# A change to a kernel

A Trainium2 kernel in raw Bass. Each change is traced through the code before it is run; then its result is given, and at the end why.

## The inputs

From the reference program:

~~~python
kernel_name = 'mk_conv_preact_d4_conv_nchw64_r2_9d4c15'
~~~

The reference program's inputs, by name, type and shape:

~~~text
x: float32 [2, 32, 64, 64]
L0_conv_conv_w: float32 [32, 32, 3, 3]
L0_conv_off_w: float32 [18, 32, 3, 3]
L0_conv_off_b: float32 [18]
L0_conv_mask_w: float32 [9, 32, 3, 3]
L0_conv_mask_b: float32 [9]
L0_conv_gamma: float32 [32]
L0_conv_beta: float32 [32]
L1_conv_weight: float32 [32, 32, 1, 1]
L1_conv_alpha_x: float32 []
L1_conv_alpha_w: float32 []
L2_conv_offset_w: float32 [18, 32, 3, 3]
L2_conv_offset_b: float32 [18]
L2_conv_deform_w: float32 [32, 32, 3, 3]
L2_conv_deform_b: float32 [32]
L3_conv_w1: float32 [32, 32]
L3_conv_b1: float32 [32]
L3_conv_w2: float32 [32, 32]
L3_conv_b2: float32 [32]
L3_conv_w3: float32 [32, 32]
L3_conv_b3: float32 [32]
~~~

## The kernel

This version passes the check below. Parts that the changes do not touch are left out, as marked.

~~~python
import concourse.bass as bass
from concourse import mybir
from contextlib import ExitStack
F32 = mybir.dt.float32
BF16 = mybir.dt.bfloat16
I32 = mybir.dt.int32
U32 = mybir.dt.uint32
ALU = mybir.AluOpType
ACT = mybir.ActivationFunctionType
AXIS_X = mybir.AxisListType.X
B, C, H, W = 2, 32, 64, 64
N = H * W
TAPS = 9
P = 128
TILES = N // P
GRID = H + 1
QPIX = -(-GRID * GRID // P) * P
QTILES = QPIX // P
BLK = 512
NBLK = N // BLK
CORNERS = 4
OFFS = 3 * TAPS
BN_EPS = 1e-5
GN_EPS = 1e-5
POOL_CONSTS = 10 + 12
DEFORMS = 2
SPLITS = 3
PAIRS = TILES // 2
KEY_PAIRS = TILES // 2
FIRST_MERGED = 6
MERGED = (PAIRS - FIRST_MERGED) // 2
CHUNKS = [2] * 8 + [3] * 4 + [2] * 2 + [0] * 2
MERGED_CHUNKS = [2, 2, 3, 3, 1, 2, 3, 3, 1, 2, 3, 3, 2, 2, 0, 0]
SUM_AT = [1, 2, 3, 4, 5, 6, 7]
MERGED_SUM_AT = [2, 3, 6, 7, 10, 11, 14]
SCORES, SUMS, FREE, SAMPLES = 0, 4, 5, 7
def build(nc, x, off_w, off_b, conv_w, gamma, beta, l1_w, l1_ax, l1_aw, off2_w, off2_b, conv2_w, conv2_b,
          w12, b12, w3, b3, out):
    ctx = ExitStack()
    with ctx:
        def sb(name, shape, dt=F32):
            return ctx.enter_context(nc.sbuf_tensor(name, shape, dt))
        def sem(name):
            return ctx.enter_context(nc.semaphore(name))
        quad_table = [[nc.dram_tensor(f"quad_table_{d}_{b}", [QPIX, CORNERS * C], F32, kind="Internal").ap()
                       for b in range(B)] for d in range(DEFORMS)]
        xs = sb("x_state", [C, B, N])
        y_all = sb("y_or_attention", [P, B * N])
        ys = y_all[0:C, :].rearrange("p (b n) -> p b n", b=B)
        att = y_all[:, :].bitcast(BF16).rearrange("p (s n) -> p s n", s=4)
        qa, ka, qb, kb = (att[:, s, :] for s in range(4))
        quads = sb("quads", [P, B, QPIX])
        arena = sb("quad_rows_or_splits", [P, 6144])
        quad_rows = arena[:, 0:QTILES * P].rearrange("p (t e) -> p t e", t=QTILES)
        parts = arena[0:2 * C, :].bitcast(BF16).rearrange("p (s n) -> p s n", s=SPLITS)
        g2 = sb("normed", [2 * C, N])
        scratch = sb("scratch", [P, 4096])
        probs = sb("probs", [P, 2, 2 * BLK])
        gathered = sb("gathered", [P, 2, TAPS * CORNERS * C])
        weighted = sb("weighted", [P, CORNERS * TAPS * C])
        sampled = sb("sampled", [P, 2, TAPS * C])
        vals = sb("vals", [3 * C, 2, 3 * P])
        corner_w = sb("corner_w", [P, B * TILES, TAPS * CORNERS])
        index_f = sb("index_f", [P, B * TILES + 2, TAPS])
        index_u = sb("index_u", [P, 2, TAPS], U32)
        base = sb("base", [P, TILES, TAPS, 2])
        ident = sb("ident", [P, P])
        ident_h = sb("ident_h", [P, P], BF16)
# ... lines 69 to 87 left out
        psum = ctx.enter_context(nc.psum_tensor("psum", [P, 8, BLK], F32))
        def part(n, width, dt=F32):
            a = scratch[:, n:n + width]
            return a if dt == F32 else a.bitcast(dt)
        CO = TILES * TAPS * 2
        offs = part(0, TILES * OFFS)
        flat_offs = part(864, 2 * BLK).rearrange("p (h n) -> p h n", h=2)
        pos = part(864, CO)
# ... lines 96 to 104 left out
        pool_consts = sem("pool_consts"); ident_made = sem("ident_made"); bias_spread = sem("bias_spread")
# ... lines 106 to 109 left out
        rows_turned = sem("rows_turned"); rows_copied = sem("rows_copied")
        rows_stored = [[sem(f"rows_stored_{d}_{b}") for b in range(B)] for d in range(DEFORMS)]
        mask_ready = sem("mask_ready"); index_ready = sem("index_ready")
        gathers = [sem(f"gathers_{u}") for u in range(2)]
        tile_steps = sem("tile_steps"); samples = sem("samples_ready"); turned = sem("samples_turned")
        vals_ready = sem("vals_ready"); outs = sem("outs_done"); outs_read = sem("outs_read")
        bn_out = sem("bn_out")
# ... lines 117 to 127 left out
        SHIFTS = [(sy, sx, [(dy, dx) for dy in range(2) for dx in range(2)
                            if (dy == 1 or sy == 0) and (dx == 1 or sx == 0)]) for sy in range(2) for sx in range(2)]
        N_CONST = 16 * (9 * DEFORMS + 14)
        CHUNK_N = TILES // NBLK * NBLK
        NM_STEPS, SUM_STEPS = 5, 7
        def lin(n, scale=1, off=0):
            var, step, start = n
            if isinstance(var, int):
                return (var * step + start) * scale + off
            return var * (step * scale) + (start * scale + off)
        def wait(eng, semaphore, value):
            if not isinstance(value, int) or value > 0:
                eng.wait_ge(semaphore, value)
        def norm_at(stage, b):
            return [(0, 0), (0, 1), (0, B), (1, 0), (2, 0), (1, 1), (2, 1), (3, 0), (3, 1)].index((stage, b))
        def phase(d, b):
            return B * d + b
        def pair_of(i, step=1, start=0):
            return (i, step, start)
        def tile_no(d, b, pair, u):
            var, step, start = pair
            return (var, 2 * step, 2 * start + TILES * phase(d, b) + u)
        def merged_pair(j, t):
            var, step, start = j
            return (var, 2 * step, 2 * start + FIRST_MERGED + t // 2), t % 2
        def quad_write(op, q, d, b, on_scalar=False):
            dy, dx = q // 2, q % 2
            dst = quads[C * q:C * q + C, b, 0:GRID * GRID].rearrange("p (y x) -> p y x", x=GRID)
            dst = dst[:, 1 - dy:1 - dy + H, 1 - dx:1 - dx + W]
            src = xs[:, b, :].rearrange("p (y x) -> p y x", x=W)
            n = norm_at(2 * d, b)
            if on_scalar:
                return op(dst, src, ACT.Identity, scale=norm[:, n, 0:1], bias=norm[:, n, 1:2])
            return op(dst, src, norm[:, n, 0:1], norm[:, n, 1:2], ALU.mult, ALU.add)
        def signs(b):
            return y_all[C * 2:C * 3, b * N:(b + 1) * N]
        @block.sync
        def _(sp):
            for b in range(B):
                sp.dma_start(xs[:, b, :], x[b].rearrange("c h w -> c (h w)")).then_inc(x_loaded[b], 16)
            sp.wait_ge(pool_consts, 2)
            for d, w in enumerate((off_w, off2_w)):
                for s, (sy, sx, cover) in enumerate(SHIFTS):
                    for dy, dx in cover:
                        q = 2 * dy + dx
                        sp.dma_start(off_w_sb[d][C * q:C * q + C, s, 0:OFFS - TAPS * d],
                                     w[sy + dy, sx + dx]).then_inc(consts_loaded, 16)
            sp.dma_start(off_b_row[:, 0, :], off_b).then_inc(consts_loaded, 16)
            sp.dma_start(off_b_row[:, 1, 0:2 * TAPS], off2_b).then_inc(consts_loaded, 16)
            for d, w in enumerate((conv_w, conv2_w)):
                sp.dma_start(conv_w_sb[d][:, :, :], w.rearrange("g p o -> p g o")).then_inc(consts_loaded, 16)
            for j, v in enumerate((gamma, beta, conv2_b)):
                sp.dma_start(col[:, j:j + 1], v).then_inc(consts_loaded, 16)
            for j, v in enumerate((l1_ax, l1_aw)):
                sp.dma_start(alpha[:, j:j + 1], v.to_broadcast([C, 1])).then_inc(consts_loaded, 16)
            sp.dma_start(l1_tmp[:, 0, :], l1_w).then_inc(consts_loaded, 16)
            sp.dma_start(w12_sb[0:C, :], w12).then_inc(consts_loaded, 16)
            sp.dma_start(w12_sb[C:C + 1, :], b12).then_inc(consts_loaded, 16)
            sp.dma_start(w3_sb[0:C, 0:C], w3).then_inc(consts_loaded, 16)
            sp.dma_start(w3_sb[C:C + 1, 0:C], b3).then_inc(consts_loaded, 16)
            for d in range(DEFORMS):
                for b in range(B):
                    for g0, g1 in ((0, 3), (3, 6), (6, 9)):
                        t0, t1 = 4 * g0, min(4 * g1, QTILES)
                        sp.wait_ge(rows_copied, 9 * phase(d, b) + g1)
                        sp.dma_start(quad_table[d][b].rearrange("(t p) e -> p t e", p=P)[:, t0:t1, :],
                                     quad_rows[:, t0:t1, :]).then_inc(rows_stored[d][b], 16)
            for b in range(B):
                sp.wait_ge(f_parts, b + 1)
                if b:
                    sp.wait_ge(summed, KEY_PAIRS * NBLK * b)
                hi, mid, lo = (parts[:, s, :] for s in range(SPLITS))
                for dst, at, src in ((qa, 0, hi), (qa, 1, hi), (qa, 2, mid), (qa, 3, mid), (qb, 0, hi), (qb, 1, lo)):
                    sp.dma_start(dst[C * at:C * at + C, :], src[0:C, :]).then_inc(spread[b], 16)
                for dst, at, src in ((ka, 0, hi), (ka, 1, mid), (ka, 2, hi), (ka, 3, mid), (kb, 0, lo), (kb, 1, hi)):
                    sp.dma_start(dst[C * at:C * at + C, :], src[C:2 * C, :]).then_inc(spread[b], 16)
                sp.wait_ge(x_final, NBLK * (b + 1))
                sp.dma_start(out[b].rearrange("c h w -> c (h w)"), xs[:, b, :]).then_inc(out_stored, 16)
            sp.wait_ge(out_stored, 16 * B)
        @block.gpsimd
        def _(pool):
            made = [0]
            def const(ins):
                made[0] += 1
                ins.then_inc(pool_consts, 1)
                pool.wait_ge(pool_consts, made[0])
            for d in range(DEFORMS):
                const(pool.memset(off_w_sb[d][:, :, :], 0.0))
            for b in range(B):
                const(pool.memset(quads[:, b, :], 0.0))
            const(pool.memset(eps[:, :], GN_EPS))
            const(pool.memset(ident[:, :], 0.0))
            pool.affine_select(out=ident[:, :], in_=ident[:, :], compare_op=ALU.not_equal, fill=1.0, base=0,
                               pattern=[[-1, P]], channel_multiplier=1).then_inc(ident_made, 1)
            pool.wait_ge(ident_made, 1)
            pool.tensor_copy(ident_h[:, :], ident[:, :]).then_inc(ident_made, 1)
            pool.wait_ge(ident_made, 2)
            const(pool.memset(ones[:, :], 1.0))
            const(pool.memset(w3_sb[0:C, C:2 * C], 0.0))
            const(pool.memset(w3_sb[C:C + 1, C:2 * C], 1.0))
            const(pool.memset(index_f[:, :, :], 0.0))
            for h in range(2):
                rows = slice(64 * h, 64 * h + 64)
                for ky in range(3):
                    const(pool.iota(base[rows, :, 3 * ky:3 * ky + 3, 0], [[2, TILES], [0, 3]], base=h + ky,
                                    channel_multiplier=0, allow_small_or_imprecise_dtypes=True))
                    const(pool.iota(base[rows, :, 3 * ky:3 * ky + 3, 1], [[0, TILES], [1, 3]], base=0,
                                    channel_multiplier=1, allow_small_or_imprecise_dtypes=True))
            assert made[0] == POOL_CONSTS
            for d in range(DEFORMS):
                pool.wait_ge(norm_ready, norm_at(2 * d, 0) + 1)
                quad_write(pool.tensor_scalar, 3, d, 0).then_inc(quads_ready, 1)
                def gather(b, u):
                    for k in range(TAPS):
                        pool.indirect_dma_start(
                            out=gathered[:, u, k * CORNERS * C:(k + 1) * CORNERS * C], out_offset=None,
                            in_=quad_table[d][b],
                            in_offset=bass.IndirectOffsetOnAxis(ap=index_u[:, u, k:k + 1], axis=0),
                        ).then_inc(gathers[u], 16)
                for b in range(B):
                    pool.wait_ge(rows_stored[d][b], 48)
                    if b == 0:
                        pool.wait_ge(index_ready, d + 1)
                        gather(b, 0)
                        gather(b, 1)
                    with pool.Fori(1 if b == 0 else 0, PAIRS) as i:
                        for u in range(2):
                            pool.wait_ge(samples, lin(tile_no(d, b, pair_of(i), u), 1, -1))
                            pool.nop(nofuse=True)
                            gather(b, u)
        @block.vector
        def _(v):
            count = [0]
            def step(ins):
                count[0] += 1
                ins.then_inc(dve, 1)
                v.wait_ge(dve, count[0])
            def normalise(n, tensor, gammas=None):
                for j, piece in enumerate(tensor):
                    last = v.bn_stats(stats[:, j, :], piece)
# ... lines 268 to 281 left out
            def pieces(t, b):
                return [t[:, b, BLK * j:BLK * j + BLK] for j in range(NBLK)]
            def two_quads(d, b):
                normalise(norm_at(2 * d, b), pieces(xs, b))
                for q in range(2):
                    quad_write(v.tensor_scalar, q, d, b).then_inc(quads_ready, 1)
            def offsets_of(d):
                width = OFFS - TAPS * d
                return offs[:, 0:TILES * width].rearrange("p (t c) -> p t c", c=width), width
            def corners(d, b):
                o, width = offsets_of(d)
                for h in range(2):
                    v.wait_ge(convs_turned, 2 * phase(d, b) + h + 1)
                    for g in range(4):
                        t = 16 * h + 4 * g
                        last = v.tensor_tensor(
                            o[:, t:t + 4, :],
                            psum[:, FREE + h, :].rearrange("p (t g c) -> p g t c", g=4, c=C)[:, g, :, 0:width],
                            off_b_all[:, d, None, 0:width].to_broadcast([P, 4, width]), ALU.add)
                last.then_inc(offs_ready, 1)
                v.wait_ge(offs_ready, phase(d, b) + 1)
                p4 = pos.rearrange("p (t k) -> p t k", t=TILES)
                step(v.tensor_tensor(p4, o[:, :, 0:2 * TAPS], base[:, :, :, :].rearrange("p t k c -> p t (k c)"), ALU.add))
                step(v.tensor_scalar(pos, pos, 0.0, float(H + 1), ALU.max, ALU.min))
                step(v.tensor_copy(floor_i, pos))
                step(v.tensor_copy(floor_f, floor_i))
                step(v.tensor_tensor(above, floor_f, pos, ALU.is_gt))
                step(v.tensor_tensor(floor_f, floor_f, above, ALU.subtract))
                step(v.tensor_scalar(floor_f, floor_f, float(H), None, ALU.min))
            def indices(d, b):
                o, width = offsets_of(d)
                fr = frac[:, :, :, :, :].rearrange("p t k c w -> p (t k c) w")
                step(v.tensor_tensor(fr[:, :, 1], pos, floor_f, ALU.subtract))
                step(v.tensor_scalar(fr[:, :, 0], fr[:, :, 1], -1.0, 1.0, ALU.mult, ALU.add))
                tk = frac[:, :, :, :, :].rearrange("p t k c w -> p (t k) c w")
                if d == 0:
                    v.wait_ge(mask_ready, b + 1)
                    step(v.tensor_tensor(frac[:, :, :, 0, :], frac[:, :, :, 0, :],
                                         o[:, :, 2 * TAPS:, None].to_broadcast([P, TILES, TAPS, 2]), ALU.mult))
                mine = slice(TILES * b, TILES * b + TILES)
                cw = corner_w[:, mine, :].rearrange("p t (k y x) -> p (t k) y x", k=TAPS, y=2)
                for dx in range(2):
                    v.tensor_tensor(cw[:, :, :, dx], tk[:, :, 0, :],
                                    tk[:, :, 1, dx:dx + 1].to_broadcast([P, TILES * TAPS, 2]),
                                    ALU.mult)
                ff = floor_f.rearrange("p (t k c) -> p t k c", t=TILES, c=2)
                v.scalar_tensor_tensor(index_f[:, mine, :], ff[:, :, :, 0], float(GRID), ff[:, :, :, 1],
                                       ALU.mult, ALU.add).then_inc(indexed, 1)
                v.wait_ge(indexed, phase(d, b) + 1)
                if b == 0:
                    v.tensor_copy(index_u[:, :, :], index_f[:, 0:2, :]).then_inc(index_ready, 1)
            def weight_corners(d, b, pair, u):
                n = tile_no(d, b, pair, u)
                var, stp, start = pair
                v.wait_ge(gathers[u], lin((var, stp, start + PAIRS * phase(d, b)), 16 * TAPS, 16 * TAPS))
                nxt = lin((var, 2 * stp, 2 * start + TILES * b + u + 2))
                own = lin((var, 2 * stp, 2 * start + TILES * b + u))
                if isinstance(nxt, int):
                    rows, cols = slice(nxt, nxt + 1), slice(own, own + 1)
                else:
                    rows, cols = bass.ds(nxt, 1), bass.ds(own, 1)
                v.tensor_copy(index_u[:, u, :], index_f[:, rows, :].rearrange("p a k -> p (a k)"))
                wait(v, samples, lin(n))
                v.tensor_tensor(
                    weighted[:, :].rearrange("p (q k c) -> p k q c", q=CORNERS, c=C),
                    gathered[:, u, :].rearrange("p (k q c) -> p k q c", k=TAPS, q=CORNERS),
                    corner_w[:, cols, :].rearrange("p a (k q) -> p (a k) q", q=CORNERS)
                    [:, :, :, None].to_broadcast([P, TAPS, CORNERS, C]), ALU.mult).then_inc(tile_steps, 1)
            def sum_corners(d, b, pair, u):
                n = tile_no(d, b, pair, u)
                v.wait_ge(tile_steps, lin(n, 2, 1))
                half = 2 * TAPS * C
                v.tensor_tensor(weighted[:, 0:half], weighted[:, 0:half], weighted[:, half:2 * half], ALU.add)\
                    .then_inc(tile_steps, 1)
                v.wait_ge(tile_steps, lin(n, 2, 2))
                wait(v, turned, lin(n, 1, -1))
                v.tensor_tensor(sampled[:, u, :], weighted[:, 0:half // 2], weighted[:, half // 2:half], ALU.add)\
                    .then_inc(samples, 1)
            def finish(pair, u):
                v.wait_ge(outs, lin(tile_no(1, 1, pair, u), 1, 1))
                var, stp, start = pair
                at = lin((var, 2 * stp, 2 * start + u), P)
                here = slice(at, at + P) if isinstance(at, int) else bass.ds(at, P)
                v.scalar_tensor_tensor(xs[:, 1, here], psum[0:C, SAMPLES, 3 * P:4 * P], col[:, 2:3], xs[:, 1, here],
                                       ALU.add, ALU.add).then_inc(outs_read, 1)
            def do_pair(d, b, pair):
                for u in range(2):
                    weight_corners(d, b, pair, u)
                    sum_corners(d, b, pair, u)
                    if (d, b) == (1, 1):
                        finish(pair, u)
            def pairs(d, b, beside):
                for i in range(len(beside)):
                    do_pair(d, b, pair_of(i))
                    for work in beside[i]:
                        work()
                if (d, b) != (1, 1):
                    with v.Fori(len(beside), PAIRS) as i:
                        do_pair(d, b, pair_of(i))
# ... lines 381 to 509 left out
            v.wait_ge(x_loaded[0], 16)
            v.wait_ge(pool_consts, POOL_CONSTS)
            two_quads(0, 0)
            corners(0, 0)
            indices(0, 0)
            v.wait_ge(x_loaded[1], 16)
            pairs(0, 0, [[lambda: two_quads(0, 1)], [], [], [lambda: corners(0, 1)], [lambda: indices(0, 1)]])
            pairs(0, 1, [])
            v.wait_ge(outs_read, TILES * B)
            normalise(norm_at(0, B), pieces(ys, 0) + pieces(ys, 1), (col[:, 0:1], col[:, 1:2]))
            v.wait_ge(l1w_tanh, 1)
# ... lines 521 to 547 left out
            attention(1)
        @block.scalar
        def _(act):
            act.wait_ge(pool_consts, 5)
            def deviation(n):
                act.wait_ge(var_ready, n + 1)
                act.activation(mv[:, n, 2:3], mv[:, n, 1:2], ACT.Sqrt, bias=eps[:, :]).then_inc(dev_ready, 1)
            def other_quads(d, b):
                n = norm_at(2 * d, b)
                deviation(n)
                act.wait_ge(norm_ready, n + 1)
                for q in (2, 3) if b else (2,):
                    quad_write(act.activation, q, d, b, on_scalar=True).then_inc(quads_ready, 1)
            def copy_offsets(d, b):
                ph = phase(d, b)
                wait(act, indexed, ph)
                for h in range(2):
                    act.wait_ge(convs, 2 * ph + h + 1)
                    act.activation(flat_offs[:, h, :], psum[:, FREE + h, :], ACT.Identity).then_inc(convs_copied, 1)
            def masks(b):
                act.wait_ge(offs_ready, b + 1)
                o = offs[:, 0:TILES * OFFS].rearrange("p (t c) -> p t c", c=OFFS)[:, :, 2 * TAPS:]
                act.activation(o, o, ACT.Sigmoid).then_inc(mask_ready, 1)
            def rows(d, b):
                ph = phase(d, b)
                if ph:
                    act.wait_ge(rows_stored[(ph - 1) // B][(ph - 1) % B], 48)
                for g in range(9):
                    act.wait_ge(rows_turned, 9 * ph + g + 1)
                    m = min(4, QTILES - 4 * g)
                    act.activation(quad_rows[:, 4 * g:4 * g + m, :].rearrange("p t e -> p (t e)"),
                                   psum[:, SCORES + (9 * ph + g) % 2, 0:m * P], ACT.Identity).then_inc(rows_copied, 1)
            def tile(d, b, pair, u):
                n = tile_no(d, b, pair, u)
                act.wait_ge(turned, lin(n, 1, 1))
                act.activation(vals[:, u, :], psum[0:3 * C, SAMPLES, 0:3 * P], ACT.Identity).then_inc(vals_ready, 1)
            def finish(d, b, pair, u):
                n = tile_no(d, b, pair, u)
                act.wait_ge(outs, lin(n, 1, 1))
                var, stp, start = pair
                at = lin((var, 2 * stp, 2 * start + u), P)
                here = slice(at, at + P) if isinstance(at, int) else bass.ds(at, P)
                bias = {} if d == 0 else {"bias": col[:, 2:3]}
                act.activation(ys[:, b, here], psum[0:C, SAMPLES, 3 * P:4 * P], ACT.Identity, **bias)\
                    .then_inc(outs_read, 1)
            def do_pair(d, b, pair):
                for u in range(2):
                    tile(d, b, pair, u)
                    if (d, b) != (1, 1):
                        finish(d, b, pair, u)
            def pairs(d, b, beside):
                for i in range(len(beside)):
                    do_pair(d, b, pair_of(i))
                    for work in beside[i]:
                        work()
                if (d, b) != (1, 1):
                    act.preload_act_table(ACT.Identity)
                    with act.Fori(len(beside), PAIRS) as i:
                        do_pair(d, b, pair_of(i))
            def l1_tanh_and_sign(b):
                act.wait_ge(l1_g, b + 1)
                if b:
                    act.wait_ge(l1_signs, b)
# ... lines 611 to 653 left out
            copy_offsets(0, 0)
            masks(0)
            rows(0, 0)
            pairs(0, 0, [[lambda: other_quads(0, 1)], [lambda: copy_offsets(0, 1)], [], [lambda: masks(1), lambda: rows(0, 1)], []])
            pairs(0, 1, [])
            n = norm_at(0, B)
            deviation(n)
            act.activation(l1_tmp[:, 1, :], l1_tmp[:, 0, :], ACT.Tanh, scale=alpha[:, 1:2])
# ... lines 662 to 679 left out
        def _(pe):
            pe.wait_ge(consts_loaded, N_CONST)
            pe.wait_ge(pool_consts, POOL_CONSTS)
            pe.wait_ge(ident_made, 2)
            pe.matmul(psum[:, SAMPLES, 0:OFFS + 2 * TAPS], ones[0:1, :],
                      off_b_row[:, :, :].rearrange("p d c -> p (d c)")[:, 0:OFFS + 2 * TAPS],
                      start=True, stop=True).then_inc(bias_spread, 1)
            def offsets(d, b):
                ph = phase(d, b)
                pe.wait_ge(quads_ready, 4 * (ph + 1))
                wait(pe, offs_ready, ph)
                grid = quads[:, b, 0:GRID * GRID].rearrange("p (y x) -> p y x", x=GRID)
                for h in range(2):
                    for s, (sy, sx, _) in enumerate(SHIFTS):
                        for g in range(4):
                            y = 8 * (4 * h + g) + sy
                            last = pe.matmul(psum[C * g:C * g + C, FREE + h, :].rearrange("p (y x) -> p y x", x=W),
                                             off_w_sb[d][:, s, :], grid[:, y:y + 8, sx:sx + W],
                                             start=s == 0, stop=s == 3)
                    last.then_inc(convs, 1)
            def turn_offsets(d, b):
                for h in range(2):
                    pe.wait_ge(convs_copied, 2 * phase(d, b) + h + 1)
                    for t in range(4):
                        last = pe.transpose(psum[:, FREE + h, P * t:P * t + P], flat_offs[:, h, P * t:P * t + P],
                                            ident[:, :])
                    last.then_inc(convs_turned, 1)
            def rows(d, b):
                ph = phase(d, b)
                for g in range(9):
                    wait(pe, rows_copied, 9 * ph + g - 1)
                    for t in range(4 * g, min(4 * g + 4, QTILES)):
                        last = pe.transpose(psum[:, SCORES + (9 * ph + g) % 2, P * (t - 4 * g):P * (t - 4 * g) + P],
                                            quads[:, b, P * t:P * t + P], ident[:, :])
                    last.then_inc(rows_turned, 1)
            def turn(d, b, pair, u):
                n = tile_no(d, b, pair, u)
                pe.wait_ge(samples, lin(n, 1, 1))
# ... lines 718 to 729 left out
            def do_pair(d, b, pair):
                for u in range(2):
                    turn(d, b, pair, u)
                    convolve(d, b, pair, u)
            def pairs(d, b, beside):
                for i in range(len(beside)):
                    do_pair(d, b, pair_of(i))
                    for work in beside[i]:
                        work()
                if (d, b) != (1, 1):
                    with pe.Fori(len(beside), PAIRS) as i:
                        do_pair(d, b, pair_of(i))
# ... lines 742 to 837 left out
            offsets(0, 0)
            turn_offsets(0, 0)
            rows(0, 0)
            pairs(0, 0, [[], [lambda: offsets(0, 1)], [lambda: turn_offsets(0, 1)], [lambda: rows(0, 1)], []])
            pairs(0, 1, [])
            l1_products(0)
            offsets(1, 0)
# ... lines 845 to 848 left out
            pairs(1, 1, [[], [lambda: l3_projections(0)], [lambda: l3_values(0)],
                         [lambda: pe.wait_ge(f3_ready, 4), lambda: pe.wait_ge(spread[0], 16 * 12),
                          lambda: score_chunks(0, first, range(CHUNK_N // 2))],
                         [lambda: score_chunks(0, first, range(CHUNK_N // 2, CHUNK_N))],
# ... lines 853 to 861 left out
def kernel(**inputs):
# ... lines 863 to 884 left out
    for name, v in arrays.items():
        v = np.ascontiguousarray(v)
        fed[f"in_{name}"] = v
        args.append(nc.dram_tensor(f"in_{name}", v.shape, mybir.dt.from_np(v.dtype), kind="ExternalInput").ap())
    args.append(nc.dram_tensor("out_x", (B, C, H, W), F32, kind="ExternalOutput").ap())
# ... lines 890 to 893 left out
~~~

## The check

Each version is built for the chip and then run in the instruction-level simulator with its race detector on. The run must end, and the outputs must be finite and agree with the reference within bounds. A version can fail by a data race, a semaphore race, a deadlock, NaN or inf, wrong values, a read of memory that it has not written, or a refusal by the build. The simulator fills memory that was never written with NaN and refuses most reads of bytes that still belong to an earlier tile.

## Change 1, to the kernel above

~~~diff
--- before.py
+++ after.py
@@ -14,15 +14,21 @@
 P = 128
 TILES = N // P
 GRID = H + 1
-QPIX = -(-GRID * GRID // P) * P
+PITCH = W + 2
+QPIX = -(-GRID * PITCH // P) * P
 QTILES = QPIX // P
 BLK = 512
 NBLK = N // BLK
 CORNERS = 4
+GROUPS = TILES // 4
+WINDOW = 5
+NEAR = 3
+LEAD = 2 * PITCH + 4
+TAIL = 4
 OFFS = 3 * TAPS
 BN_EPS = 1e-5
 GN_EPS = 1e-5
-POOL_CONSTS = 10 + 12
+POOL_CONSTS = 11 + 12
 DEFORMS = 2
 SPLITS = 3
 PAIRS = TILES // 2
@@ -44,6 +50,8 @@
             return ctx.enter_context(nc.semaphore(name))
         quad_table = [[nc.dram_tensor(f"quad_table_{d}_{b}", [QPIX, CORNERS * C], F32, kind="Internal").ap()
                        for b in range(B)] for d in range(DEFORMS)]
+        padded = [nc.dram_tensor(f"padded_image_{b}", [LEAD + QPIX + TAIL, C], F32, kind="Internal").ap()
+                  for b in range(B)]
         xs = sb("x_state", [C, B, N])
         y_all = sb("y_or_attention", [P, B * N])
         ys = y_all[0:C, :].rearrange("p (b n) -> p b n", b=B)
@@ -52,17 +60,26 @@
         quads = sb("quads", [P, B, QPIX])
         arena = sb("quad_rows_or_splits", [P, 6144])
         quad_rows = arena[:, 0:QTILES * P].rearrange("p (t e) -> p t e", t=QTILES)
+        windows = arena[:, QTILES * P:QTILES * P + 2 * WINDOW * WINDOW * C].rearrange(
+            "p (u y e) -> p u y e", u=2, y=WINDOW)
         parts = arena[0:2 * C, :].bitcast(BF16).rearrange("p (s n) -> p s n", s=SPLITS)
         g2 = sb("normed", [2 * C, N])
         scratch = sb("scratch", [P, 4096])
-        probs = sb("probs", [P, 2, 2 * BLK])
+        work = sb("probs_or_products", [P, 4 * BLK + CORNERS * TAPS * C])
+        probs = work[:, 0:4 * BLK].rearrange("p (u n) -> p u n", u=2)
+        weighted = work[:, 4 * BLK:4 * BLK + CORNERS * TAPS * C]
+        products = work[:, 0:NEAR * NEAR * TAPS * C]
         gathered = sb("gathered", [P, 2, TAPS * CORNERS * C])
-        weighted = sb("weighted", [P, CORNERS * TAPS * C])
+        hats = sb("hats", [P, B * GROUPS * 2, 2, TAPS, NEAR])
+        near_w = sb("near_w", [P, TAPS, NEAR * NEAR])
+        reach = sb("reach", [P, 4])
+        in_reach = sb("in_reach", [1, B], U32)
+        zeros = sb("zeros", [P, LEAD * C // P])
         sampled = sb("sampled", [P, 2, TAPS * C])
         vals = sb("vals", [3 * C, 2, 3 * P])
         corner_w = sb("corner_w", [P, B * TILES, TAPS * CORNERS])
         index_f = sb("index_f", [P, B * TILES + 2, TAPS])
-        index_u = sb("index_u", [P, 2, TAPS], U32)
+        index_u = sb("index_u", [P, 4, TAPS], U32)
         base = sb("base", [P, TILES, TAPS, 2])
         ident = sb("ident", [P, P])
         ident_h = sb("ident_h", [P, P], BF16)
@@ -110,6 +127,11 @@
         rows_turned = sem("rows_turned"); rows_copied = sem("rows_copied")
         rows_stored = [[sem(f"rows_stored_{d}_{b}") for b in range(B)] for d in range(DEFORMS)]
         mask_ready = sem("mask_ready"); index_ready = sem("index_ready")
+        padded_stored = [sem(f"padded_stored_{b}") for b in range(B)]
+        window_loads = [sem(f"window_loads_{u}") for u in range(2)]
+        far_gathers = [[sem(f"far_gathers_{b}_{u}") for u in range(2)] for b in range(B)]
+        reach_ready = sem("reach_ready"); reach_turned = sem("reach_turned"); reach_known = sem("reach_known")
+        near_steps = sem("near_steps")
         gathers = [sem(f"gathers_{u}") for u in range(2)]
         tile_steps = sem("tile_steps"); samples = sem("samples_ready"); turned = sem("samples_turned")
         vals_ready = sem("vals_ready"); outs = sem("outs_done"); outs_read = sem("outs_read")
@@ -147,12 +169,17 @@
         def tile_no(d, b, pair, u):
             var, step, start = pair
             return (var, 2 * step, 2 * start + TILES * phase(d, b) + u)
+        def window_tile(b, group, slot, u):
+            var, step, start = group
+            return (var, 4 * step, 4 * start + TILES * b + 2 * slot + u)
+        def rows_at(value, size=1):
+            return slice(value, value + size) if isinstance(value, int) else bass.ds(value, size)
         def merged_pair(j, t):
             var, step, start = j
             return (var, 2 * step, 2 * start + FIRST_MERGED + t // 2), t % 2
         def quad_write(op, q, d, b, on_scalar=False):
             dy, dx = q // 2, q % 2
-            dst = quads[C * q:C * q + C, b, 0:GRID * GRID].rearrange("p (y x) -> p y x", x=GRID)
+            dst = quads[C * q:C * q + C, b, 0:GRID * PITCH].rearrange("p (y x) -> p y x", x=PITCH)
             dst = dst[:, 1 - dy:1 - dy + H, 1 - dx:1 - dx + W]
             src = xs[:, b, :].rearrange("p (y x) -> p y x", x=W)
             n = norm_at(2 * d, b)
@@ -185,6 +212,11 @@
             sp.dma_start(w12_sb[C:C + 1, :], b12).then_inc(consts_loaded, 16)
             sp.dma_start(w3_sb[0:C, 0:C], w3).then_inc(consts_loaded, 16)
             sp.dma_start(w3_sb[C:C + 1, 0:C], b3).then_inc(consts_loaded, 16)
+            for b in range(B):
+                sp.dma_start(padded[b][0:LEAD, :].rearrange("r c -> (r c)").rearrange("(p n) -> p n", p=P),
+                             zeros[:, :]).then_inc(padded_stored[b], 16)
+                sp.dma_start(padded[b][LEAD + QPIX:LEAD + QPIX + TAIL, :].rearrange("r c -> (r c)")
+                             .rearrange("(p n) -> p n", p=P), zeros[:, 0:1]).then_inc(padded_stored[b], 16)
             for d in range(DEFORMS):
                 for b in range(B):
                     for g0, g1 in ((0, 3), (3, 6), (6, 9)):
@@ -192,6 +224,9 @@
                         sp.wait_ge(rows_copied, 9 * phase(d, b) + g1)
                         sp.dma_start(quad_table[d][b].rearrange("(t p) e -> p t e", p=P)[:, t0:t1, :],
                                      quad_rows[:, t0:t1, :]).then_inc(rows_stored[d][b], 16)
+                        if d == 0:
+                            sp.dma_start(padded[b][LEAD + P * t0:LEAD + P * t1, :].rearrange("(t p) c -> p t c", p=P),
+                                         quad_rows[:, t0:t1, 3 * C:4 * C]).then_inc(padded_stored[b], 16)
             for b in range(B):
                 sp.wait_ge(f_parts, b + 1)
                 if b:
@@ -226,6 +261,7 @@
             const(pool.memset(w3_sb[0:C, C:2 * C], 0.0))
             const(pool.memset(w3_sb[C:C + 1, C:2 * C], 1.0))
             const(pool.memset(index_f[:, :, :], 0.0))
+            const(pool.memset(zeros[:, :], 0.0))
             for h in range(2):
                 rows = slice(64 * h, 64 * h + 64)
                 for ky in range(3):
@@ -237,24 +273,52 @@
             for d in range(DEFORMS):
                 pool.wait_ge(norm_ready, norm_at(2 * d, 0) + 1)
                 quad_write(pool.tensor_scalar, 3, d, 0).then_inc(quads_ready, 1)
-                def gather(b, u):
+                def gather(b, u, rows, done):
                     for k in range(TAPS):
                         pool.indirect_dma_start(
                             out=gathered[:, u, k * CORNERS * C:(k + 1) * CORNERS * C], out_offset=None,
                             in_=quad_table[d][b],
-                            in_offset=bass.IndirectOffsetOnAxis(ap=index_u[:, u, k:k + 1], axis=0),
-                        ).then_inc(gathers[u], 16)
+                            in_offset=bass.IndirectOffsetOnAxis(ap=index_u[:, rows, k:k + 1], axis=0),
+                        ).then_inc(done, 16)
+                def await_samples(n):
+                    pool.wait_ge(samples, lin(n, 1, 1))
+                    pool.nop(nofuse=True)
+                def windowed_pair(b, group, near):
+                    with pool.If(near == 0):
+                        for u in range(2):
+                            await_samples(window_tile(b, group, 0, u))
+                            gather(b, u, 2 + u, far_gathers[b][u])
+                def gathered_pair(b, group, near):
+                    var, step, start = group
+                    last = (var, step, start - 1)
+                    for u in range(2):
+                        if b == 0 or not isinstance(var, int):
+                            await_samples(window_tile(b, last, 0, u))
+                            with pool.If(near == 0):
+                                await_samples(window_tile(b, last, 1, u))
+                        else:
+                            await_samples(window_tile(b, last, 1, u))
+                        gather(b, u, u, gathers[u])
                 for b in range(B):
                     pool.wait_ge(rows_stored[d][b], 48)
                     if b == 0:
                         pool.wait_ge(index_ready, d + 1)
-                        gather(b, 0)
-                        gather(b, 1)
-                    with pool.Fori(1 if b == 0 else 0, PAIRS) as i:
                         for u in range(2):
-                            pool.wait_ge(samples, lin(tile_no(d, b, pair_of(i), u), 1, -1))
-                            pool.nop(nofuse=True)
-                            gather(b, u)
+                            gather(b, u, u, gathers[u])
+                    if d == 0:
+                        pool.wait_ge(reach_known, b + 1)
+                        near = pool.value_load(in_reach[0:1, b:b + 1], min_val=0, max_val=1)
+                        if b:
+                            gathered_pair(b, (0, 0, 0), near)
+                        windowed_pair(b, (0, 0, 0), near)
+                        with pool.Fori(1, GROUPS) as i:
+                            gathered_pair(b, (i, 1, 0), near)
+                            windowed_pair(b, (i, 1, 0), near)
+                    else:
+                        with pool.Fori(1 if b == 0 else 0, PAIRS) as i:
+                            for u in range(2):
+                                await_samples((i, 2, TILES * phase(d, b) + u - 2))
+                                gather(b, u, u, gathers[u])
         @block.vector
         def _(v):
             count = [0]
@@ -325,30 +389,47 @@
                                     tk[:, :, 1, dx:dx + 1].to_broadcast([P, TILES * TAPS, 2]),
                                     ALU.mult)
                 ff = floor_f.rearrange("p (t k c) -> p t k c", t=TILES, c=2)
-                v.scalar_tensor_tensor(index_f[:, mine, :], ff[:, :, :, 0], float(GRID), ff[:, :, :, 1],
+                v.scalar_tensor_tensor(index_f[:, mine, :], ff[:, :, :, 0], float(PITCH), ff[:, :, :, 1],
                                        ALU.mult, ALU.add).then_inc(indexed, 1)
                 v.wait_ge(indexed, phase(d, b) + 1)
                 if b == 0:
-                    v.tensor_copy(index_u[:, :, :], index_f[:, 0:2, :]).then_inc(index_ready, 1)
-            def weight_corners(d, b, pair, u):
-                n = tile_no(d, b, pair, u)
-                var, stp, start = pair
-                v.wait_ge(gathers[u], lin((var, stp, start + PAIRS * phase(d, b)), 16 * TAPS, 16 * TAPS))
-                nxt = lin((var, 2 * stp, 2 * start + TILES * b + u + 2))
-                own = lin((var, 2 * stp, 2 * start + TILES * b + u))
-                if isinstance(nxt, int):
-                    rows, cols = slice(nxt, nxt + 1), slice(own, own + 1)
-                else:
-                    rows, cols = bass.ds(nxt, 1), bass.ds(own, 1)
-                v.tensor_copy(index_u[:, u, :], index_f[:, rows, :].rearrange("p a k -> p (a k)"))
+                    v.tensor_copy(index_u[:, 0:2, :], index_f[:, 0:2, :]).then_inc(index_ready, 1)
+            def hat_weights(b):
+                delta = part(864 + CO, CO)
+                step(v.tensor_tensor(delta, pos, base[:, :, :, :].rearrange("p t k c -> p (t k c)"), ALU.subtract))
+                mine = hats[:, 2 * GROUPS * b:2 * GROUPS * (b + 1)]
+                by_tile = mine.rearrange("p (g f) c k j -> p g f (c k) j", f=2)
+                for f in range(2):
+                    for c in range(2):
+                        src = delta.rearrange("p (g f k c) -> p g f k c", g=GROUPS, f=4, c=2)[:, :, 2 + f, :, c]
+                        v.tensor_scalar(by_tile[:, :, f, TAPS * c:TAPS * c + TAPS, 0], src, -1.0, 0.0, ALU.mult, ALU.max)
+                        last = v.tensor_scalar(by_tile[:, :, f, TAPS * c:TAPS * c + TAPS, 2], src, 0.0, None, ALU.max)
+                step(last)
+                flat = mine.rearrange("p t c k j -> p j (t c k)")
+                step(v.tensor_tensor(flat[:, 1, :], flat[:, 0, :], flat[:, 2, :], ALU.add))
+                v.reduce_max(reach[:, b:b + 1], flat[:, 1, :], AXIS_X).then_inc(reach_ready, 1)
+                v.wait_ge(reach_ready, b + 1)
+                step(v.tensor_scalar(flat[:, 1, :], flat[:, 1, :], -1.0, 1.0, ALU.mult, ALU.add))
+                o, _ = offsets_of(0)
+                m = o.rearrange("p (g f) c -> p g f c", f=4)
+                for f in range(2):
+                    rows_w = by_tile[:, :, f, 0:TAPS, :]
+                    last = v.tensor_tensor(rows_w, rows_w, m[:, :, 2 + f, 2 * TAPS:, None]
+                                           .to_broadcast([P, GROUPS, TAPS, NEAR]), ALU.mult)
+                step(last)
+                v.wait_ge(reach_turned, b + 1)
+                step(v.reduce_max(reach[0:1, 2 + b:3 + b], psum[0:1, FREE, 0:P], AXIS_X))
+                v.tensor_scalar(in_reach[:, b:b + 1], reach[0:1, 2 + b:3 + b], 1.0, None, ALU.is_lt)\
+                    .then_inc(reach_known, 1)
+                v.wait_ge(reach_known, b + 1)
+            def corner_products(n, cols, u):
                 wait(v, samples, lin(n))
                 v.tensor_tensor(
                     weighted[:, :].rearrange("p (q k c) -> p k q c", q=CORNERS, c=C),
                     gathered[:, u, :].rearrange("p (k q c) -> p k q c", k=TAPS, q=CORNERS),
-                    corner_w[:, cols, :].rearrange("p a (k q) -> p (a k) q", q=CORNERS)
+                    corner_w[:, rows_at(cols), :].rearrange("p a (k q) -> p (a k) q", q=CORNERS)
                     [:, :, :, None].to_broadcast([P, TAPS, CORNERS, C]), ALU.mult).then_inc(tile_steps, 1)
-            def sum_corners(d, b, pair, u):
-                n = tile_no(d, b, pair, u)
+            def corner_sums(n, u):
                 v.wait_ge(tile_steps, lin(n, 2, 1))
                 half = 2 * TAPS * C
                 v.tensor_tensor(weighted[:, 0:half], weighted[:, 0:half], weighted[:, half:2 * half], ALU.add)\
@@ -357,6 +438,54 @@
                 wait(v, turned, lin(n, 1, -1))
                 v.tensor_tensor(sampled[:, u, :], weighted[:, 0:half // 2], weighted[:, half // 2:half], ALU.add)\
                     .then_inc(samples, 1)
+            def weight_corners(d, b, pair, u):
+                var, stp, start = pair
+                v.wait_ge(gathers[u], lin((var, stp, start + GROUPS * B + PAIRS * b), 16 * TAPS, 16 * TAPS))
+                own = lin((var, 2 * stp, 2 * start + TILES * b + u))
+                v.tensor_copy(index_u[:, u, :], index_f[:, rows_at(own + 2), :].rearrange("p a k -> p (a k)"))
+                corner_products(tile_no(d, b, pair, u), own, u)
+            def sum_corners(d, b, pair, u):
+                corner_sums(tile_no(d, b, pair, u), u)
+            def gathered_tile(b, group, u):
+                n = window_tile(b, group, 0, u)
+                var, stp, start = group
+                v.wait_ge(gathers[u], lin((var, stp, start + GROUPS * b), 16 * TAPS, 16 * TAPS))
+                for rows, ahead in ((u, 4), (2 + u, 2)):
+                    v.tensor_copy(index_u[:, rows, :],
+                                  index_f[:, rows_at(lin(n, 1, ahead)), :].rearrange("p a k -> p (a k)"))
+                corner_products(n, lin(n), u)
+                corner_sums(n, u)
+            def windowed_tile(b, group, u, near):
+                n = window_tile(b, group, 1, u)
+                var, stp, start = group
+                v.wait_ge(window_loads[u], lin((var, stp, start + GROUPS * b), 32, 32))
+                v.nop(nofuse=True)
+                with v.If(near == 1):
+                    h = hats[:, rows_at(lin((var, 2 * stp, 2 * start + 2 * GROUPS * b + u))), :, :, :]\
+                        .rearrange("p t c k j -> p (t c) k j")
+                    v.wait_ge(samples, lin(n))
+                    v.tensor_tensor(near_w[:, :, :].rearrange("p k (y x) -> p k y x", y=NEAR),
+                                    h[:, 0, :, :, None].to_broadcast([P, TAPS, NEAR, NEAR]),
+                                    h[:, 1, :, None, :].to_broadcast([P, TAPS, NEAR, NEAR]), ALU.mult)\
+                        .then_inc(tile_steps, 1)
+                    v.wait_ge(tile_steps, lin(n, 2, 1))
+                    win = windows[:, u, :, :].rearrange("p y (x c) -> p y x c", c=C)
+                    out9 = products.rearrange("p (d ky kx c) -> p d ky kx c", d=NEAR * NEAR, ky=3, c=C)
+                    w9 = near_w[:, :, :].rearrange("p (ky kx) d -> p d ky kx", ky=3)
+                    for dy in range(NEAR):
+                        for dx in range(NEAR):
+                            d9 = NEAR * dy + dx
+                            last = v.tensor_tensor(out9[:, d9], win[:, dy:dy + 3, dx:dx + 3, :],
+                                                   w9[:, d9, :, :, None].to_broadcast([P, 3, 3, C]), ALU.mult)
+                    last.then_inc(tile_steps, 1)
+                    v.wait_ge(tile_steps, lin(n, 2, 2))
+                    wait(v, turned, lin(n, 1, -1))
+                    v.reduce_sum(sampled[:, u, :], products.rearrange("p (d n) -> p n d", d=NEAR * NEAR), AXIS_X)\
+                        .then_inc(samples, 1)
+                with v.If(near == 0):
+                    v.wait_ge(far_gathers[b][u], lin(group, 16 * TAPS, 16 * TAPS))
+                    corner_products(n, lin(n), u)
+                    corner_sums(n, u)
             def finish(pair, u):
                 v.wait_ge(outs, lin(tile_no(1, 1, pair, u), 1, 1))
                 var, stp, start = pair
@@ -370,6 +499,23 @@
                     sum_corners(d, b, pair, u)
                     if (d, b) == (1, 1):
                         finish(pair, u)
+            def grouped_pairs(b, beside):
+                near = v.value_load(in_reach[0:1, b:b + 1], min_val=0, max_val=1) if b == 0 else None
+                for i in range(len(beside)):
+                    for u in range(2):
+                        if i % 2:
+                            windowed_tile(b, (0, 0, i // 2), u, near)
+                        else:
+                            gathered_tile(b, (0, 0, i // 2), u)
+                    for job in beside[i]:
+                        job()
+                if b:
+                    near = v.value_load(in_reach[0:1, b:b + 1], min_val=0, max_val=1)
+                with v.Fori(len(beside) // 2, GROUPS) as i:
+                    for u in range(2):
+                        gathered_tile(b, (i, 1, 0), u)
+                    for u in range(2):
+                        windowed_tile(b, (i, 1, 0), u, near)
             def pairs(d, b, beside):
                 for i in range(len(beside)):
                     do_pair(d, b, pair_of(i))
@@ -512,9 +658,11 @@
             two_quads(0, 0)
             corners(0, 0)
             indices(0, 0)
+            hat_weights(0)
             v.wait_ge(x_loaded[1], 16)
-            pairs(0, 0, [[lambda: two_quads(0, 1)], [], [], [lambda: corners(0, 1)], [lambda: indices(0, 1)]])
-            pairs(0, 1, [])
+            grouped_pairs(0, [[lambda: two_quads(0, 1)], [], [], [lambda: corners(0, 1)],
+                              [lambda: indices(0, 1), lambda: hat_weights(1)], []])
+            grouped_pairs(1, [])
             v.wait_ge(outs_read, TILES * B)
             normalise(norm_at(0, B), pieces(ys, 0) + pieces(ys, 1), (col[:, 0:1], col[:, 1:2]))
             v.wait_ge(l1w_tanh, 1)
@@ -572,6 +720,8 @@
                 ph = phase(d, b)
                 if ph:
                     act.wait_ge(rows_stored[(ph - 1) // B][(ph - 1) % B], 48)
+                    if ph <= B:
+                        act.wait_ge(padded_stored[ph - 1], 80)
                 for g in range(9):
                     act.wait_ge(rows_turned, 9 * ph + g + 1)
                     m = min(4, QTILES - 4 * g)
@@ -604,6 +754,40 @@
                     act.preload_act_table(ACT.Identity)
                     with act.Fori(len(beside), PAIRS) as i:
                         do_pair(d, b, pair_of(i))
+            def load_window(b, group, u):
+                var, stp, start = group
+                for half in range(2):
+                    first = lin((var, 4 * stp, 4 * start + 2 + u), 2 * PITCH * C,
+                                (LEAD - 2 * PITCH - 2 + half * PITCH) * C)
+                    src = bass.AP(padded[b].tensor, first, [[C, W], [PITCH * C, WINDOW], [1, WINDOW * C]])
+                    act.dma_start(windows[W * half:W * half + W, u, :, :], src).then_inc(window_loads[u], 16)
+            def grouped_pairs(b, beside):
+                def windowed_pair(group, nxt_b, nxt):
+                    for u in range(2):
+                        pair = (group[0], 2 * group[1], 2 * group[2] + 1)
+                        tile(0, b, pair, u)
+                        finish(0, b, pair, u)
+                        if nxt is not None:
+                            load_window(nxt_b, nxt, u)
+                if b == 0:
+                    act.wait_ge(padded_stored[0], 80)
+                    for u in range(2):
+                        load_window(0, (0, 0, 0), u)
+                for i in range(len(beside)):
+                    if i % 2:
+                        windowed_pair((0, 0, i // 2), b, (0, 0, i // 2 + 1))
+                    else:
+                        do_pair(0, b, pair_of(i))
+                    for job in beside[i]:
+                        job()
+                act.preload_act_table(ACT.Identity)
+                with act.Fori(len(beside) // 2, GROUPS - 1) as i:
+                    do_pair(0, b, (i, 2, 0))
+                    windowed_pair((i, 1, 0), b, (i, 1, 1))
+                do_pair(0, b, pair_of(PAIRS - 2))
+                if b == 0:
+                    act.wait_ge(padded_stored[1], 80)
+                windowed_pair((0, 0, GROUPS - 1), b + 1, (0, 0, 0) if b == 0 else None)
             def l1_tanh_and_sign(b):
                 act.wait_ge(l1_g, b + 1)
                 if b:
@@ -654,8 +838,9 @@
             copy_offsets(0, 0)
             masks(0)
             rows(0, 0)
-            pairs(0, 0, [[lambda: other_quads(0, 1)], [lambda: copy_offsets(0, 1)], [], [lambda: masks(1), lambda: rows(0, 1)], []])
-            pairs(0, 1, [])
+            grouped_pairs(0, [[lambda: other_quads(0, 1)], [lambda: copy_offsets(0, 1)], [],
+                              [lambda: masks(1), lambda: rows(0, 1)], [], []])
+            grouped_pairs(1, [])
             n = norm_at(0, B)
             deviation(n)
             act.activation(l1_tmp[:, 1, :], l1_tmp[:, 0, :], ACT.Tanh, scale=alpha[:, 1:2])
@@ -688,7 +873,7 @@
                 ph = phase(d, b)
                 pe.wait_ge(quads_ready, 4 * (ph + 1))
                 wait(pe, offs_ready, ph)
-                grid = quads[:, b, 0:GRID * GRID].rearrange("p (y x) -> p y x", x=GRID)
+                grid = quads[:, b, 0:GRID * PITCH].rearrange("p (y x) -> p y x", x=PITCH)
                 for h in range(2):
                     for s, (sy, sx, _) in enumerate(SHIFTS):
                         for g in range(4):
@@ -704,6 +889,9 @@
                         last = pe.transpose(psum[:, FREE + h, P * t:P * t + P], flat_offs[:, h, P * t:P * t + P],
                                             ident[:, :])
                     last.then_inc(convs_turned, 1)
+            def turn_reach(b):
+                pe.wait_ge(reach_ready, b + 1)
+                pe.transpose(psum[0:1, FREE, 0:P], reach[:, b:b + 1], ident[:, :]).then_inc(reach_turned, 1)
             def rows(d, b):
                 ph = phase(d, b)
                 for g in range(9):
@@ -838,7 +1026,9 @@
             offsets(0, 0)
             turn_offsets(0, 0)
             rows(0, 0)
-            pairs(0, 0, [[], [lambda: offsets(0, 1)], [lambda: turn_offsets(0, 1)], [lambda: rows(0, 1)], []])
+            turn_reach(0)
+            pairs(0, 0, [[], [lambda: offsets(0, 1)], [lambda: turn_offsets(0, 1)], [lambda: rows(0, 1)],
+                         [lambda: turn_reach(1)], []])
             pairs(0, 1, [])
             l1_products(0)
             offsets(1, 0)
~~~

### Trace

1. Hunks in order.
- Constants: PITCH 66, QPIX from GRID*PITCH, GROUPS 8, LEAD 136, TAIL 4, POOL_CONSTS 23.
- DRAM: `padded[b]`, 4492 rows of C.
- SBUF: `windows` in the arena tail; `work` holds probs, `weighted` and `products`; new `hats`, `near_w`, `reach`, `in_reach`, `zeros`; `index_u` has 4 rows.
- Semaphores: padded_stored, window_loads, far_gathers, reach_ready/turned/known, near_steps.
- `quad_write` uses the new pitch.
- sync: two stores of `zeros` into each `padded[b]`, plus a third store per row group when d == 0.
- gpsimd: memset of `zeros`, gathers split by `near`.
- vector: `hat_weights`, gathered and windowed tiles.
- scalar: a padded_stored wait in `rows`, `load_window`, grouped pairs.
- tensor: new pitch, `turn_reach` into bank FREE (5).

2. Sizes. 65*66 = 4290, so QPIX = 34*128 = 4352, and QTILES stays 34, as 4225 gave before. `windows` ends at 4352 + 2*25*32 = 5952, inside 6144. `products` needs 9*9*32 = 2592 of the 3200 columns of `work`. `zeros` has 136*32/128 = 34 columns, and LEAD*C = 4352 = 128*34. TAIL*C = 128, one column. These shapes agree. The net SBUF growth is about 7.4 KB per partition (`hats` 6912 B, `near_w` 324, `zeros` 136, the rest under 100). Lines 69 to 87 are left out, so no total can be formed.

3. Window addresses. Is the last load in bounds? `first` in rows is 2*66*tile + 2 + 66*half. For tile 31, half 1: 4092 + 2 + 66 = 4160; adding x = 63, four pitches (264) and 4 more columns gives row 4491, the last of 4492. For tile 2, half 0, `first` is 266, which is LEAD + 2*66 + 2*66 - 2 - 2*66, image row 4 less two rows and two columns. Columns -2 and -1 fall on columns 64 and 65 of the previous row, which the quads memset leaves zero. Image row 65 reaches padded row 4491, where the TAIL rows 4488 to 4491 supply zeros. The geometry is right, provided the LEAD and TAIL rows really hold zeros.

4. Who writes those zeros, and when? The stores are:
`sp.dma_start(padded[b][0:LEAD, :]..., zeros[:, :]).then_inc(padded_stored[b], 16)`
and the TAIL store from `zeros[:, 0:1]`. The source is written by `const(pool.memset(zeros[:, :], 0.0))` on gpsimd.
Counting `const` calls: two off_w_sb memsets (1, 2), two quads (3, 4), eps 5, ident 6, ones 7, w3_sb 8 and 9, index_f 10, zeros 11. The iotas are 12 to 23, matching POOL_CONSTS = 11 + 12.
The sync queue before these stores has one wait: `sp.wait_ge(pool_consts, 2)`. It covers off_w_sb only. No other wait stands between it and the new stores; the constant loads are only started, and the next wait is `sp.wait_ge(rows_copied, ...)`, after the stores.
So the DMA read of `zeros` needs pool_consts at 2, while the write is increment 11. Nothing orders the pair.

5. Can another path order them? The sync block is printed whole, and the hunk adds five lines, none a wait. A DMA waits for nothing itself: the Trainium skill's DMA page states that semaphore waits happen on the issuing sequencer. The issuing sequencer has passed value 2 only. Meanwhile gpsimd, after increment 2, must still fill two quads planes of 4352 fp32 per partition and several smaller tensors before reaching `zeros`. The queue holds some thirty short loads in that time, so the read most likely comes first and finds unwritten bytes. The missing order holds on every schedule.

6. padded_stored consumers. Each image gets 2 zero stores and 3 group stores, 5*16 = 80. ACT waits for 80 before the first `load_window` of each image, and in `rows` before reusing quad_rows when ph is 1 or 2. The count is right, but it orders the loads after the stores, not the stores after the memset.

7. Bank FREE. `turn_reach(0)` waits reach_ready 1, incremented after `corners(0, 0)` has read banks 5 and 6. Vector reads it after reach_turned 1. The next write of bank 5, `offsets(0, 1)`, comes on PE after pair 0; `turn` there waits samples 1, which vector increments only after `hat_weights(0)` has stepped past its reduce. Closed by `pe.wait_ge(samples, lin(n, 1, 1))`. `turn_reach(1)` waits reach_ready 2, likewise after `corners(0, 1)`.

8. Does `hat_weights(1)` deadlock? Vector reaches it after tiles 8 and 9 of pair 4 and waits reach_turned 2. PE issues `turn_reach(1)` after its own pair 4, which needs samples 10, already given by vector, and vals from ACT's pair 4, which follows ACT's `rows(0, 1)`. That needs rows_turned from PE's beside[3] and rows_stored[0][0] from sync. No cycle appears.

9. `delta` at scratch 1440 to 2016 and `pos` at 864 overlap flat_offs (864 to 1888). ACT's `copy_offsets(0, 1)` waits indexed 1, which now comes before the end of `hat_weights(0)`. It also sits after ACT's pairs 0 and 1, whose `turned` waits need samples issued after `hat_weights(0)`. That closes it.

10. Index rows. Vector rewrites `index_u[:, u, :]` after waiting for that group's gathers, and rows 2+u in the next group after `far_gathers` when near is 0. Pool waits for the matching samples before reading: for group 1, `await_samples` on tile u and, when near is 0, tile 2+u. The gathered slot is also free by then.

11. Window slots. ACT reloads slot u after `finish`, which waits outs n+1, hence samples n+1, given by vector's last read of the window products. Vector's group 0 waits window_loads 32 and group 1 waits 64; two loads of 16 each match.

12. Hat weights. For delta d the three weights are max(-d, 0), 1-|d| and max(d, 0), and `win[:, dy:dy + 3, dx:dx + 3, :]` pairs tap ky and offset dy with row ky+dy. Tiles 4g+2+f match slot 1. The arithmetic holds.

13. Weighing. The one fault found is step 4: the stores from `zeros` wait for pool_consts 2 while the memset is increment 11. It occurs at the start of the run and on every schedule the two accesses are unordered. The same fault may also show as a read of unwritten bytes, but with the race detector on, the DMA read against the gpsimd memset of the same SBUF bytes is the likely report. The forecast is a data race on `zeros`.

Verdict before the run: it fails with a data race (chance of passing: 6 in 100).

### Result

The version failed with a data race.

~~~text
RaceCondition: Single-core race (core 0)
READ(zeros) without proper synchronization with prior op WRITE(zeros) which is Pool instruction #18, but this READ is only synchronized with Pool instructions through #6. The current op is SDMA packets on HWDGE queue of SP (qSPDynamicHW) engines 0,1,2,3,4,5,6,7,8,9,10,11,12,13,14,15 (#34 on engine 0).
Prior Instruction I-181 :  PL Memset wait:S[pool_consts]>=10 out=[dt.float32@zeros_set:[[34, 128], [1, 34]]] mode=Const constant=0  update:S[pool_consts]++1
Current Instruction I-87 :  SP DMACopy out=[dt.float32@padded_image_0_set:[[34, 128], [1, 34]]] in=[dt.float32@zeros_set:[[34, 128], [1, 34]]] queue=qSPDynamicHW mode=Copy oob_is_err=True cce_op=AluOpType.bypass single_packet=False ant_dge_precooked=True  update:S[padded_stored_0]+=16
~~~

## Trying a fix

Step 4 found this fault: the prior write, Pool instruction #18, is the `zeros` memset, pool_consts increment 11, while SP's READ is ordered only through Pool #6. SP must wait for 11; one wait before the loop covers all four stores, both images included.

~~~diff
--- before.py
+++ after.py
@@ -214,4 +214,5 @@
             sp.dma_start(w3_sb[C:C + 1, 0:C], b3).then_inc(consts_loaded, 16)
             for b in range(B):
+                sp.wait_ge(pool_consts, 11)
                 sp.dma_start(padded[b][0:LEAD, :].rearrange("r c -> (r c)").rearrange("(p n) -> p n", p=P),
                              zeros[:, :]).then_inc(padded_stored[b], 16)
~~~

With `pool_consts` at 11 the memset of `zeros` has completed before SP issues any of the four stores; the wait stands in the loop and is already met for the second image. Pool's constants wait for nothing from SP, so no cycle arises, and each `padded_stored` total stays 80. The remaining risk is a fault in the windowed path that this early race hid, though its counts, slots and index rows agree in the printed code. A pass is likely. Chance of passing: 77 in 100.

The patched version passed the check.

The pass confirms that ordering the four stores after the memset removes the race and that no second fault shows; the patched version was not run on a chip. The patch cures the fault. It gives up only the overlap of these stores with Pool's constants 3 to 11. The cause says "one wait before the loop", but the patch puts the wait inside `for b in range(B):`, where its second turn is redundant; before the loop once would do.

## Why change 1 failed

A DMA's source must be complete before the issuing sequencer dispatches the DMA; the rule comes from the message and the DMA page of the Trainium skill, which puts any semaphore wait on that sequencer. Before the change `sp.wait_ge(pool_consts, 2)` sufficed, because the two `off_w_sb` memsets were the only Pool writes that SP's constant loads had to follow.

A chip could be harmed too: nothing there orders the pair, and both `quads` memsets stand ahead of `zeros`, so unset bytes could land in the TAIL rows, which the window of tile 31 reads (not run). There they belong to image row 65, whose weight is 0 because `pos` is clamped to 65, the largest row in `base`; so only bytes that read as NaN or infinity could change a value.

The trace in hindsight. The trace's forecast was right, and by the real cause; step 4 decided it. Step 5's "most likely comes first" is a guess about timing that the message goes against: it names the WRITE as the prior op and the READ as the current one.

Step 7 is false in a detail: "comes on PE after pair 0"; `offsets(0, 1)` stands in the second list, so it follows pair 1. Its closure stands, since pair 1 also needs samples issued after `hat_weights(0)`. Steps 7 and 9 touch `turn`, which is partly left out, though its printed wait suffices.

Step 3's proviso is too wide: the lowest windowed tile is 2, whose window starts at row 266, so no load reads the LEAD rows 0 to 135. Of the two, only the TAIL rows are read, though both stores race.

The patched version, with the other code unchanged, settles the doubts of steps 2, 3 and 6 to 12 for the check, but only for the branch on `near` that each image took; the result does not say which.

To carry over. When a DMA is added that reads a buffer an engine writes, find the increment that marks that write complete and check that a wait on the issuing queue, directly or through another engine, covers it. Here the count 11 names the memset because `const` waits for each increment before the next.
